# A change to a kernel

A Trainium2 kernel in raw Bass. Each change is traced through the code before it is run; then its result is given, and at the end why.

## The inputs

From the reference program:

~~~python
kernel_name = 'mk_seq_preln_d2_jaxref_r8_e67c14'
~~~

The reference program's inputs, by name, type and shape:

~~~text
L0_attn_tokens: float32 [8, 256, 128]
L0_attn_Wq: float32 [128, 256]
L0_attn_Wkv: float32 [128, 1280]
L0_attn_Wout: float32 [1024, 128]
L0_ffn_w_gate: int32 [384, 128]
L0_ffn_w_up: int32 [384, 128]
L0_ffn_w_down: int32 [128, 384]
L1_attn_W: float32 [128]
L1_attn_U: float32 [128]
L1_attn_time_mix_k: float32 [1, 1, 128]
L1_attn_time_mix_v: float32 [1, 1, 128]
L1_attn_time_mix_r: float32 [1, 1, 128]
L1_attn_Wk: float32 [128, 128]
L1_attn_Wv: float32 [128, 128]
L1_attn_Wr: float32 [128, 128]
L1_attn_Wo: float32 [128, 128]
L1_ffn_router_w: float32 [128, 8]
L1_ffn_router_b: float32 [8]
L1_ffn_w1: float32 [8, 128, 512]
L1_ffn_b1: float32 [8, 512]
L1_ffn_w2: float32 [8, 512, 128]
L1_ffn_b2: float32 [8, 128]
~~~

## The kernel

This version passes the check below. Parts that the changes do not touch are left out, as marked.

~~~python
from contextlib import ExitStack
import concourse.bass as bass
from concourse import mybir
F32 = mybir.dt.float32
BF16 = mybir.dt.bfloat16
I32 = mybir.dt.int32
U32 = mybir.dt.uint32
ALU = mybir.AluOpType
ACT = mybir.ActivationFunctionType
AX = mybir.AxisListType
P = 128
BATCH, T = 8, 256
TOKENS = BATCH * T
TILES = TOKENS // P
TPB = T // P
LN_EPS = 1e-5
HEADS, DK, DV = 16, 16, 64
PAIRS = HEADS // 2
NORM_FLOOR = 1e-24
RSQRT_MAGIC = float(0x5F3759DF)
class At:
# ... lines 22 to 25 left out
    def count(self, per, k=0):
        n = self.c * per + k
        return max(n, 0) if isinstance(self.i, int) else self.i * (2 * per) + n
    def half(self, per, k=0):
        return self.i * per + (self.c // 2 * per + k)
class Chain:
    def __init__(self, eng, sem, base=0):
        self.eng, self.sem, self.base, self.n = eng, sem, base, 0
# ... lines 34 to 37 left out
    def wait(self):
        self.eng.wait_ge(self.sem, self.base + self.n)
    def __call__(self, ins):
        self.done(ins)
        self.wait()
# ... lines 43 to 49 left out
def rsqrt(nc, link, y, x, a, yi, xi):
    rsqrt_guess(nc, link, yi, xi)
    for _ in range(3):
        rsqrt_step(nc, link, y, x, a)
QUADS = HEADS // 4
GROUPS_QK = HEADS // 8
def attention_phase(nc, x_in, Wq, Wkv, Wout, ident_in, pick_in, sel_in, halves_in, x_res, sem_of, load_next, prepare_next, ahead, wkv):
    with ExitStack() as ctx:
        def sb(name, shape, dt=F32):
            return ctx.enter_context(nc.sbuf_tensor("at_" + name, shape, dt))
        def bank(name, shape=(P, 512)):
# ... lines 61 to 68 stand in the diff
        pick = sb("pick", [P, 3, 32])
        sel_f32 = sb("sel_f32", [3 * HEADS, PAIRS, P])
        sel = sb("sel", [3 * HEADS, PAIRS, P], BF16)
        ident16 = sb("ident16", [P, P], BF16)
        stats = sb("stats", [P, TILES, 6])
        mv = sb("mv", [P, TILES, 2])
        rstd = sb("rstd", [P, TILES])
# ... lines 76 to 78 left out
        xnT = [sb(f"xnT{i}", [P, T]) for i in range(2)]
# ... lines 80 to 88 left out
        OUT, QK, VS = slice(0, 32), slice(32, 96), slice(96, 128)
        z, zx, zy, za = (sb("z" + n, [P, 128]) for n in ("", "x", "y", "a"))
        r_qk = [sb(f"r_qk{i}", [P, TPB, 2, HEADS]) for i in range(3)]
        r4 = [sb(f"r4{i}", [P, TPB, HEADS]) for i in range(3)]
        key_factor = [sb(f"key_factor{i}", [P, TPB, HEADS]) for i in range(2)]
        norm, th, inv_n, f = (sb(n, [P, TPB, HEADS]) for n in ("norm", "th", "inv_n", "f"))
        f_rest = sb("f_rest", [P, TPB, HEADS])
        f_parts = sb("f_parts", [P, TPB, P], BF16)
        fT = sb("fT", [3 * HEADS, T], BF16)
        sim = [bank(f"sim{i}", (P, 2, 512)) for i in range(2)]
        av = bank("av")
        m0, m1, m2 = (bank(f"misc{i}") for i in range(3))
# ... lines 101 to 108 stand in the diff
        ns_done, ns_copied, nst_done, ns_read = sem("ns_done"), sem("ns_copied"), sem("nst_done"), sem("ns_read")
        v_done, v_ready, vsum_ready, v_scaled = sem("v_done"), sem("v_ready"), sem("vsum_ready"), sem("v_scaled")
        key_factor_ready = sem("key_factor_ready")
# ... lines 112 to 115 left out
        bc_done, on_ready = sem("bc_done"), sem("on_ready")
        out_done, x1_ready = sem("out_done"), sem("x1_ready")
        dve_chain, pool_chain = sem("dve_chain"), sem("pool_chain")
# ... lines 119 to 139 stand in the diff
        def _(pe):
            mm = nc.tensor.matmul
            def transpose_x(b, bank):
                pe.wait_ge(xn_ready, b + 1)
                for t in range(TPB):
                    last = nc.tensor.transpose(bank[:, t * P:(t + 1) * P], xn[:, t, :], ident[:, :])
                last.then_inc(tx_done, 1)
            def project_qk(b, s, bank):
                pe.wait_ge(xT_ready, b + 1)
                for g in range(GROUPS_QK):
                    last = mm(bank[:, g * T:(g + 1) * T], w_qk[:, s, g, :], xnT[b % 2][:, :], start=True, stop=True)
# ... lines 151 to 157 stand in the diff
                if out_of is not None:
                    pe.wait_ge(osq_ready, QUADS * (out_of + 1))
                    turns += (0, 1)
                if qk_of is not None:
# ... lines 162 to 186 left out
            def values(Q):
# ... lines 188 to 192 left out
                for half in range(2):
                    pe.wait_ge(attn_ready, 2 * Q + half + 1)
# ... lines 195 to 223 left out
            def slot(b):
# ... lines 225 to 260 left out
                if far:
                    pe.wait_ge(v_ready, 4 * (b + 1) + 4)
                    transpose_x(b + 2, m0)
                if old:
                    pe.wait_ge(ns_read, b + 2)
                    output(b - 2, m1)
                attend(4 * b + 3)
# ... lines 268 to 279 stand in the diff
            project_v(0, 1, m2)
            transpose_norms(1, m1)
            pe.wait_ge(v_ready, 1)
            project_v(0, 2, m0)
# ... lines 284 to 288 left out
            pe.wait_ge(ns_read, 1)
# ... lines 290 to 294 left out
            pe.wait_ge(w_out_loaded, 16)
# ... lines 296 to 337 left out
            ahead.down(pe, 1, y_bank)
            ahead.gate(pe, 2, 0, g_bank)
            pe.wait_ge(ns_read, BATCH + 2)
            output(last, m1)
            ahead.gate(pe, 2, 1, g_bank)
# ... lines 343 to 349 stand in the diff
                    act.wait_ge(v_done, 4 * (b - 1))
                nc.scalar.copy(xnT[b % 2][:, :], bank[:, 0:T]).then_inc(xT_ready, 1)
            def copy_v(b, j, bank):
# ... lines 353 to 355 left out
                if b:
                    act.wait_ge(vsum_ready, 2 * (b - 1) + j // 2 + 1)
                t, half = j // 2, slice(j % 2 * 512, (j % 2 + 1) * 512)
                nc.scalar.copy(v_raw[b % 2][:, t, half], bank[:, :])
                nc.scalar.activation(sq_v[:, t, half], bank[:, :], ACT.Square).then_inc(v_ready, 1)
# ... lines 361 to 381 left out
            def copy_ob(Q):
# ... lines 383 to 386 left out
                nc.scalar.copy(ob[b % 3][:, 2 * n:2 * n + 2, :], av[:, :].rearrange("p (s t) -> p s t", s=2)).then_inc(ob_ready, 1)
# ... lines 388 to 390 left out
            def copy_norms(n, bank):
# ... lines 392 to 394 left out
                nc.scalar.copy(squares[:, :], bank[:, 0:T]).then_inc(ns_copied, 1)
            def copy_fT(b, bank):
# ... lines 397 to 399 left out
                nc.scalar.copy(fT[:, :], bank[0:3 * HEADS, :].bitcast(BF16)[:, 0:T]).then_inc(fT_ready, 1)
# ... lines 401 to 404 left out
            def slot(b):
# ... lines 406 to 418 left out
                if far:
                    copy_xT(b + 2, m0)
                if nxt:
                    attend(4 * b + 3)
                if far:
                    keep_qk(b + 2, 0, m0)
# ... lines 425 to 432 stand in the diff
            copy_norms(1, m1)
            copy_v(0, 1, m2)
            copy_v(0, 2, m0)
            copy_v(0, 3, m2)
            relu(0)
            copy_xT(1, m0)
            keep_qk(1, 0, m1)
            keep_qk(1, 1, m2)
            for b in range(BATCH):
                if b == LAST - 1:
                    act.wait_ge(wkv.loaded, 160)
# ... lines 444 to 468 left out
        def _(dve):
# ... lines 470 to 521 left out
            def slot(b):
# ... lines 523 to 552 left out
                if b == LAST - 1:
                    first_statistics(0)
            def first_statistics(c):
                dve.wait_ge(x1_ready, 2 * c + 2)
                ahead.statistics(link, ahead.of_ffn, c * TPC, c)
# ... lines 558 to 565 stand in the diff
                    link.done(v.bn_aggr(mv[:, t, :], stats[:, t, :]))
                link.wait()
# ... lines 568 to 580 stand in the diff
            for b in range(BATCH):
                slot(b)
            o, last = LAST - 1, LAST
            scale_ob(o, 0, of_last[0])
            scale_ob(o, 1, of_last[1])
            ahead.hidden(dve, 0, 0, u_bank)
# ... lines 587 to 610 left out
            ahead.inverse_deviations(link, ahead.of_mix, 2 * TPC, 3 * TPC, ahead.ln_ready)
            residual(last, m1)
        @block.gpsimd
# ... lines 614 to 619 stand in the diff
            pool.wait_ge(ident_loaded, 16)
            g.tensor_copy(ident16[:, :], ident[:, :]).then_inc(consts_ready, 1)
            pool.wait_ge(picks_loaded, 48)
# ... lines 623 to 630 left out
            def inverse_norms(n, out_of, qk_of):
                pool.wait_ge(ns_read, n)
                if qk_of is not None:
                    pool.wait_ge(vsum_ready, 2 * qk_of + 2)
# ... lines 635 to 643 left out
                if qk_of is not None:
                    r = r_qk[qk_of % 3]
                    squared = zy[:, QK].rearrange("p (m h e) -> p m e h", h=4, e=2)
                    link(g.tensor_tensor(r[:, :, :, :].rearrange("p t s (g e h) -> p (t s g) e h", e=2, h=4), squared, squared, ALU.mult))
                    g.tensor_tensor(key_factor[qk_of % 2][:, :, :], r[:, :, 1, :],
                                    zy[:, VS].rearrange("p (t h) -> p t h", t=TPB), ALU.mult).then_inc(key_factor_ready, 1)
                    link.done(g.tensor_tensor(r4[qk_of % 3][:, :, :], r[:, :, 0, :], r[:, :, 0, :], ALU.mult))
                if out_of is not None:
# ... lines 652 to 654 left out
                    g.tensor_tensor(norm[:, :, :], z[:, OUT].rearrange("p (t h) -> p t h", t=TPB), fy, ALU.mult).then_inc(n_ready, 1)
                    link.done(g.tensor_tensor(inv_n[:, :, :], fy, r_qk[out_of % 3][:, :, 0, :], ALU.mult))
                link.wait()
# ... lines 658 to 667 left out
            def slot(b):
                nxt = b + 1 <= LAST
                square_ob(4 * b)
                square_ob(4 * b + 1)
                inverse_norms(b + 2, b - 1 if b else None, b + 1 if nxt else None)
                square_ob(4 * b + 2)
# ... lines 674 to 680 stand in the diff
                slot(b)
            inverse_norms(BATCH + 2, LAST, None)
            factors(LAST)
CHUNKS = 4
TPC = TILES // CHUNKS
CW = TPC * P
HIDDEN = 384
HB = HIDDEN // P
INT_SCALE = 1.0 / 127.0
class FfnInputs:
    def __init__(self, ctx, nc):
# ... lines 692 to 694 left out
        self.ident = ctx.enter_context(nc.sbuf_tensor("ff_ident", [P, P], F32))
        self.loaded, self.w_ready = (ctx.enter_context(nc.semaphore(n)) for n in ("ff_loaded", "ff_w_ready"))
    def load(self, sp, w_gate_t, w_up_t, w_down_t, ident_in):
        sp.dma_start(self.w_int[:, 0, :], w_gate_t).then_inc(self.loaded, 16)
        sp.dma_start(self.w_int[:, 1, :], w_up_t).then_inc(self.loaded, 16)
        sp.dma_start(self.w_int[:, 2, :].rearrange("p (k d) -> p k d", k=HB),
                     w_down_t.rearrange("(k p) d -> p k d", p=P)).then_inc(self.loaded, 16)
        sp.dma_start(self.ident[:, :], ident_in).then_inc(self.loaded, 16)
    def dequantise(self, pool, g):
        pool.wait_ge(self.loaded, 64)
# ... lines 705 to 709 left out
class WkvInputs:
    def __init__(self, ctx, nc):
        def sb(name, shape):
            return ctx.enter_context(nc.sbuf_tensor("wk_" + name, shape, F32))
        self.w = {m: sb("w_" + m, [P, P]) for m in ("k", "v", "r", "o")}
        self.w_old = {m: sb("w_old_" + m, [P, P]) for m in MIX}
        self.ident, self.minus = sb("ident", [P, P]), sb("minus", [P, P])
        self.cols, self.keep = sb("cols", [P, 5]), sb("keep", [P, 3])
        self.minus_u = sb("minus_u", [P, 1])
        self.loaded, self.prepared = (
            ctx.enter_context(nc.semaphore("wk_" + n)) for n in ("loaded", "prepared"))
# ... lines 721 to 723 left out
        for m, src in zip(("k", "v", "r", "o"), weights_t):
# ... lines 725 to 737 left out
EXPERTS, EXPERT_HIDDEN, CAPACITY = 8, 512, 320
SLOTS = EXPERTS * CAPACITY
KB = EXPERT_HIDDEN // P
# ... lines 741 to 751 left out
class MoeInputs:
    def __init__(self, ctx, nc):
        def sb(name, shape):
            return ctx.enter_context(nc.sbuf_tensor("mo_" + name, shape, F32))
        self.ident, self.tri32 = sb("ident", [P, P]), sb("tri32", [P, P])
        self.iota, self.tokens = sb("iota", [P, EXPERTS]), sb("tokens", [P, TILES])
        self.rw, self.rb = sb("rw", [P, EXPERTS]), sb("rb", [P, EXPERTS])
        self.b1_rows, self.b2 = sb("b1_rows", [EXPERTS * KB, P]), sb("b2", [P, EXPERTS * P])
# ... lines 760 to 764 left out
        self.blank_ready, self.emptied, self.zeroed = (
            ctx.enter_context(nc.semaphore("mo_" + n)) for n in ("blank_ready", "emptied", "zeroed"))
        self.consts_loaded, *self.w1_loaded = (ctx.enter_context(nc.semaphore(n)) for n in ("mo_consts", "mo_w1_0", "mo_w1_1"))
        self.w2_loaded = [ctx.enter_context(nc.semaphore(f"mo_w2_{i}")) for i in range(2)]
    def load(self, sp, a):
        for dst, src in ((self.ident[:, :], a["c_ident"]), (self.rw[:, :], a["router_w"]), (self.tri32[:, :], a["tri"]),
                         (self.iota[:, :], a["iota"]), (self.tokens[:, :], a["tokens"]),
                         (self.rb[:, :], a["router_b"].partition_broadcast(P)),
                         (self.b1_rows[:, :], a["b1"].rearrange("e (k p) -> (e k) p", p=P)),
                         (self.b2[:, :], a["b2"].rearrange("e d -> (e d)").partition_broadcast(P))):
# ... lines 775 to 798 left out
class Ahead:
    def __init__(self, ctx, nc, ffn, x_res):
        def sb(name, shape):
            return ctx.enter_context(nc.sbuf_tensor("ah_" + name, shape, F32))
        def sem(name):
            return ctx.enter_context(nc.semaphore("ah_" + name))
        self.nc, self.ffn, self.x_res = nc, ffn, x_res
        self.xf, self.xfT = sb("xf", [P, TPC, P]), [sb(f"xfT{i}", [P, CW]) for i in range(2)]
# ... lines 807 to 814 left out
        self.gate_done, self.silu_ready, self.up_done, self.h_ready = (
            sem("gate_done"), sem("silu_ready"), sem("up_done"), sem("h_ready"))
# ... lines 817 to 824 left out
    def transpose(self, src, xt, done):
        for a in range(TPC):
            last = self.nc.tensor.transpose(xt[:, a * P:(a + 1) * P], src(a), self.ffn.ident[:, :])
        last.then_inc(done, 1)
# ... lines 829 to 834 left out
    def gate(self, pe, c, k, bank):
        pe.wait_ge(self.xfT_ready, c + 1)
        if HB * c + k:
            pe.wait_ge(self.silu_ready, HB * c + k)
        self.nc.tensor.matmul(bank, self.ffn.w_gu[:, 0, k * P:(k + 1) * P], self.xfT[c % 2][:, :], start=True,
                              stop=True).then_inc(self.gate_done, 1)
    def up(self, pe, c, k, bank):
        pe.wait_ge(self.xfT_ready, c + 1)
        if HB * c + k:
            pe.wait_ge(self.h_ready, HB * c + k)
        self.nc.tensor.matmul(bank, self.ffn.w_gu[:, 1, k * P:(k + 1) * P], self.xfT[c % 2][:, :], start=True,
                              stop=True).then_inc(self.up_done, 1)
    def down(self, pe, c, bank):
        pe.wait_ge(self.h_ready, HB * c + HB)
        if c:
            pe.wait_ge(self.xf_added, c)
        for a in range(TPC):
            for k in range(HB):
                done = self.nc.tensor.matmul(bank[:, a * P:(a + 1) * P], self.h[:, k, a * P:(a + 1) * P], self.ffn.w_dn[:, k, :],
                                             start=k == 0, stop=k == HB - 1)
        done.then_inc(self.down_done, 1)
# ... lines 856 to 866 left out
    def normalize_w(self, act, c):
        act.wait_ge(self.ln_ready, c + 1)
        if c:
            act.wait_ge(self.tw_done, c)
        self.normalize(lambda a: self.xw[:, a, :], c, self.of_mix, 2 * c * TPC, self.xw_ready)
# ... lines 872 to 886 left out
    def hidden(self, dve, c, k, bank):
        dve.wait_ge(self.silu_ready, HB * c + k + 1)
        dve.wait_ge(self.up_done, HB * c + k + 1)
        if c:
            dve.wait_ge(self.down_done, c)
        self.nc.vector.tensor_tensor(self.h[:, k, :], self.silu[k][:, :], bank, ALU.mult).then_inc(self.h_ready, 1)
# ... lines 893 to 909 left out
    def inverse_deviations(self, link, t, first, end, done):
        nc = self.nc
        var, rstd, a = (t[n][:, first:end] for n in ("var", "rstd", "a"))
        link.wait()
        link(nc.vector.tensor_scalar(var, t["mv"][:, first:end, 1], LN_EPS, None, ALU.add))
        rsqrt(nc, link, rstd, var, a, rstd.bitcast(I32), var.bitcast(I32))
        self.shifts(t, first, end, done)
# ... lines 917 to 919 left out
class RouteState:
    def __init__(self, ctx, nc):
        def sb(name, shape, dt=F32):
            return ctx.enter_context(nc.sbuf_tensor("ro_" + name, shape, dt))
# ... lines 924 to 926 left out
def mid_phase(nc, ahead, wkv, moe, state, x_res, sem_of, load_next):
    with ExitStack() as ctx:
        def sb(name, shape, dt=F32):
            return ctx.enter_context(nc.sbuf_tensor("mi_" + name, shape, dt))
        def bank(name):
            return ctx.enter_context(nc.psum_tensor("mi_" + name, [P, 512], F32))
        sem = sem_of("mi")
        NB = CW // T
        LAST = CHUNKS - 1
# ... lines 936 to 951 left out
        tri, ones = sb("tri", [P, P], BF16), sb("ones", [P, P], BF16)
        low_iota, bound = (sb(n, [P, EXPERTS]) for n in ("low_iota", "bound"))
        slot_base, one_row, centring, rwc = (
            sb("slot_base", [P, EXPERTS]), sb("one_row", [1, P]), sb("centring", [P, P]), sb("rwc", [P, EXPERTS]))
# ... lines 956 to 961 left out
        mask = sb("mask", [P, TILES, EXPERTS], BF16)
# ... lines 963 to 967 left out
        xt, g_bank, u_bank, d_bank, v_bank, r_bank, yf_bank, yw_bank = (
            bank(n) for n in ("xt", "g", "u", "d", "v", "r", "yf", "yw"))
        ROUTED = ((0, 2 * TPC), (2 * TPC, 3 * TPC), (3 * TPC, TILES))
        def route_bank(r):
            first, end = ROUTED[r]
            bank_of = u_bank if r == len(ROUTED) - 1 else g_bank
            return bank_of[:, 0:(end - first) * EXPERTS].rearrange("p (t e) -> p t e", e=EXPERTS)
# ... lines 975 to 979 left out
        pp_ready, sums_ready, v_used, totals = sem("pp_ready"), sem("sums_ready"), sem("v_used"), sem("totals")
        u_ready, e_ready = sem("u_ready"), sem("e_ready")
        gate_part, log_gate, gated = sem("gate_part"), sem("log_gate"), sem("gated")
        log_ready, inv_ready, scaled_ready, rw_ready, out_done, xw_added = (
            sem("log_ready"), sem("inv_ready"), sem("scaled_ready"), sem("rw_ready"), sem("out_done"), sem("xw_added"))
        var_ready, log_var, seed_ready = sem("var_ready"), sem("log_var"), sem("seed_ready")
        logits_done, shifted, exp_ready = sem("logits_done"), sem("shifted"), sem("exp_ready")
        mask_ready, counts_done, routed = sem("mask_ready"), sem("counts_done"), sem("routed")
# ... lines 988 to 995 left out
        def _(sp):
            load_next(sp)
        @block.gpsimd
        def _(pool):
# ... lines 1000 to 1021 left out
        def _(pe):
            mm = nc.tensor.matmul
# ... lines 1024 to 1042 left out
            def project_k(c):
                pe.wait_ge(wkv.prepared, 9)
                pe.wait_ge(ahead.prepared, 3)
                pe.wait_ge(xwT_ready, c + 1)
                if c:
                    pe.wait_ge(u_ready, 4 * c)
                project("k", c, d_bank).then_inc(k_done, 1)
            def subtract_max(c):
                pe.wait_ge(pp_ready, c + 1)
                mm(by_batch(d_bank), minus[:, :], pp[:, :, 0:T], start=False, stop=True, skip_group_check=True).then_inc(d_done, 1)
# ... lines 1053 to 1061 left out
            def gate(c, k, bank):
                pe.wait_ge(ahead.xfT_ready, c + 1)
                pe.wait_ge(ahead.silu_ready, HB * c + max(k - 1, 0))
                mm(bank[:, :], ahead.ffn.w_gu[:, 0, k * P:(k + 1) * P], ahead.xfT[c % 2][:, :], start=True,
                   stop=True).then_inc(ahead.gate_done, 1)
# ... lines 1067 to 1073 stand in the diff
                pe.wait_ge(rw_ready, c + 1)
                if c:
                    pe.wait_ge(xw_added, c)
                else:
                    pe.wait_ge(ahead.silu_ready, HB * CHUNKS)
# ... lines 1079 to 1081 left out
            def centre():
                pe.wait_ge(consts, 10)
                pe.wait_ge(ahead.silu_ready, HB * CHUNKS)
                mm(g_bank[:, 0:EXPERTS], centring[:, :], rwt[:, :], start=True, stop=True).then_inc(centred, 1)
            def logit(c):
                pe.wait_ge(rwc_ready, 1)
                pe.wait_ge(xmT_ready, c + 1)
                if c == LAST:
                    pe.wait_ge(ahead.h_ready, HB * CHUNKS)
                elif c > 1:
                    pe.wait_ge(routed, group_of(c))
                at = c * TPC - ROUTED[group_of(c)][0]
# ... lines 1094 to 1111 stand in the diff
            project_v(0)
            project_r(0)
            up(2, 0, u_bank)
            up(2, 1, yf_bank)
            project_k(1)
# ... lines 1117 to 1122 left out
            gate(3, 2, g_bank)
            ahead.down(pe, 2, yf_bank[:, :])
            output(0)
            project_r(1)
            up(3, 0, u_bank)
            centre()
# ... lines 1129 to 1161 stand in the diff
                act.wait_ge(ahead.ln_ready, c + 3)
                ahead.normalize(lambda a: rows[:, c * TPC + a, 0:P], c, ln, (2 * c + 3) * TPC, xm_ready)
            def copy_m(c):
# ... lines 1165 to 1167 left out
                nc.scalar.copy(xmT[:, :], xt[:, :]).then_inc(xmT_ready, 1)
            def weigh(c, half):
# ... lines 1170 to 1172 left out
                if c and half:
                    act.wait_ge(totals, c)
                elif c:
                    act.wait_ge(sums_ready, 2 * c)
                for n, (scale, bias) in enumerate(((1.0, below), (-1.0, above))):
                    if c:
                        act.wait_ge(e_ready, 4 * (c - 1) + 2 * half + n + 1)
                    nc.scalar.activation(full(u[2 * half + n]), by_batch(d_bank), ACT.Relu, scale=scale, bias=bias).then_inc(u_ready, 1)
                for n, dst in enumerate(exps):
                    act.wait_ge(u_ready, 4 * c + 2 * half + n + 1)
                    nc.scalar.activation(dst, full(u[2 * half + n]), ACT.Exp, scale=-1.0).then_inc(e_ready, 1)
# ... lines 1184 to 1189 left out
            def invert(c):
                act.wait_ge(totals, c + 1)
# ... lines 1192 to 1196 left out
            def gate(c):
                act.wait_ge(r_done, c + 1)
                if c:
                    act.wait_ge(log_gate, c)
                nc.scalar.activation(soft[:, :], r_bank[:, :], ACT.Abs).then_inc(gate_part, 1)
                act.wait_ge(gate_part, 3 * c + 1)
                nc.scalar.activation(soft[:, :], soft[:, :], ACT.Exp, scale=-1.0).then_inc(gate_part, 1)
                act.wait_ge(gate_part, 3 * c + 2)
                nc.scalar.activation(soft[:, :], soft[:, :], ACT.Ln, bias=1.0).then_inc(gate_part, 1)
# ... lines 1206 to 1208 left out
            def exp_logits(r):
                n = ROUTED[r][1] - ROUTED[r][0]
                act.wait_ge(shifted, r + 1)
                if r:
                    act.wait_ge(routed, r)
                nc.scalar.activation(expd[:, 0:n, :], logits[:, 0:n, :], ACT.Exp).then_inc(exp_ready, 1)
# ... lines 1215 to 1225 left out
            for k, bank_of in enumerate((g_bank, yw_bank, g_bank)):
                ahead.silu_of(act, 3, k, bank_of[:, :])
            nc.scalar.preload_act_table_set("natural_log_exp_and_others")
            weigh(1, 0)
            weigh(1, 1)
            act.wait_ge(centred, 1)
# ... lines 1232 to 1239 stand in the diff
            normalize_m(0)
            weigh(2, 0)
# ... lines 1242 to 1254 stand in the diff
            seeds(2)
            gate(3)
            normalize_m(2)
            invert(3)
            open_gate(3)
            exp_logits(1)
# ... lines 1261 to 1265 left out
        def _(dve):
# ... lines 1267 to 1273 left out
            def add_output(c):
                dve.wait_ge(out_done, c + 1)
                ahead.add(c, yw_bank[:, :], xw_added)
                dve.wait_ge(xw_added, c + 1)
                ahead.statistics(link, ln, (2 * c + 3) * TPC, c)
                ahead.averages(link, ln, *norm_columns(c)).then_inc(var_ready, 1)
            def inverse_deviations(c):
                first, end = norm_columns(c)
                var, rstd, a, y = ln["mv"][:, first:end, 1], ln["rstd"][:, first:end], ln["a"][:, first:end], seed[:, first:end]
                dve.wait_ge(seed_ready, c + 1)
                link(stt(a, var, LN_EPS, y, ALU.add, ALU.mult))
                link(stt(a, a, -0.5, y, ALU.mult, ALU.mult))
                link(stt(rstd, a, 1.5, y, ALU.add, ALU.mult))
                ahead.shifts(ln, first, end, ahead.ln_ready)
            def running_max(c):
                dve.wait_ge(k_done, c + 1)
                if c:
                    dve.wait_ge(d_done, c)
                for b in range(NB):
                    done = v.tensor_tensor_scan(pp[:, b, 1:T + 1], decay[:, 1:2].to_broadcast([P, T]), by_batch(d_bank)[:, b, :],
                                                MIN_P, ALU.add, ALU.max)
# ... lines 1295 to 1301 stand in the diff
                for n, src in enumerate((ev, e2b)):
                    for b in range(NB):
                        done = v.tensor_tensor_scan(sums[:, n, b, 1:T + 1], e1b[:, b, :], src[:, b, :], 0.0, ALU.mult, ALU.add)
# ... lines 1305 to 1310 stand in the diff
                dve.wait_ge(sums_ready, 2 * c + 2)
                link(tt(past[:, :, :, :], sums[:, :, :, 0:T], e1[:, :, :].unsqueeze(1).to_broadcast([P, 2, NB, T]), ALU.mult))
                dve.wait_ge(v_used, c + 1)
                tt(total_of[:, :, :, :], past[:, :, :, :], here[:, :, :, :], ALU.add).then_inc(totals, 1)
            def gate(c):
                dve.wait_ge(gate_part, 3 * c + 3)
                stt(r_bank[:, :], r_bank[:, :], 0.0, soft[:, :], ALU.min, ALU.subtract).then_inc(log_gate, 1)
            def finish(c):
                dve.wait_ge(inv_ready, c + 1)
                dve.wait_ge(totals, c + 1)
                tt(scaled[:, :, :, :], total_of[:, :, :, :], inv_den[:, :, :].unsqueeze(1).to_broadcast([P, 2, NB, T]),
                   ALU.mult).then_inc(scaled_ready, 1)
                dve.wait_ge(scaled_ready, c + 1)
                link(stt(full(q), scaled[:, 1, :, :], -2.0, scaled[:, 0, :, :], ALU.add, ALU.mult))
                dve.wait_ge(gated, c + 1)
                if c:
                    dve.wait_ge(out_done, c)
                stt(full(rw), full(q), -1.0, by_batch(r_bank), ALU.mult, ALU.mult).then_inc(rw_ready, 1)
            def shape_of(r):
                return [P, ROUTED[r][1] - ROUTED[r][0], EXPERTS]
            def shift(r):
# ... lines 1332 to 1341 left out
                tt(own, own, top[:, 0:n].unsqueeze(2).to_broadcast(shape), ALU.subtract).then_inc(shifted, 1)
                dve.wait_ge(shifted, r + 1)
            def choose(r):
# ... lines 1345 to 1359 left out
                tt(mask[:, first:end, :], hot[:, 0, 0:n, :], hot[:, 1, 0:n, :], ALU.add).then_inc(mask_ready, 1)
# ... lines 1361 to 1371 left out
            def place(r):
                first, end = ROUTED[r]
                n, shape = end - first, shape_of(r)
                own = lambda t: t[:, 0:n, :]
                both = [P, 2, n, EXPERTS]
                dve.wait_ge(counts_done, r + 1)
                link(tt(own(over), route_bank(r), bound[:, :].unsqueeze(1).to_broadcast(shape), ALU.is_gt))
                link(stt(own(slot), own(over), FAR, route_bank(r), ALU.mult, ALU.add))
                link(tt(prod[:, :, 0:n, :], hot[:, :, 0:n, :], own(slot).unsqueeze(1).to_broadcast(both), ALU.mult))
                link(v.reduce_sum(place_of[:, :, 0:n], prod[:, :, 0:n, :], AX.X))
                v.tensor_copy(put[:, :, first:end], place_of[:, :, 0:n]).then_inc(routed, 1)
                dve.wait_ge(routed, r + 1)
# ... lines 1384 to 1389 left out
            total(0)
            ahead.hidden(dve, 2, 0, u_bank[:, :])
            gate(0)
            ahead.hidden(dve, 2, 1, yf_bank[:, :])
            running_max(1)
            ahead.hidden(dve, 2, 2, u_bank[:, :])
# ... lines 1396 to 1426 stand in the diff
            finish(3)
# ... lines 1428 to 1435 stand in the diff
            place(2)
def moe_phase(nc, inputs, state, a, out, x_res, sem_of):
    with ExitStack() as ctx:
        def sb(name, shape, dt=F32):
            return ctx.enter_context(nc.sbuf_tensor("mo_" + name, shape, dt))
        def bank(name):
            return ctx.enter_context(nc.psum_tensor("mo_" + name, [P, 512], F32))
        sem = sem_of("mo")
        slots, answers, emptied, zeroed = inputs.slots, inputs.answers, inputs.emptied, inputs.zeroed
        ident, b1_rows, b2, w1, w2 = inputs.ident, inputs.b1_rows, inputs.b2, inputs.w1, inputs.w2
        consts_loaded, w1_loaded, w2_loaded = inputs.consts_loaded, inputs.w1_loaded, inputs.w2_loaded
        SLOT_TILES, HALF, PAIR, RING = SLOTS // P, P // 2, 5, 6
        LAST = EXPERTS - 1
# ... lines 1449 to 1451 left out
        to, gate = sb("to", [P, SLOT_TILES], U32), sb("gate", [P, SLOT_TILES])
# ... lines 1453 to 1457 left out
        h_bank = [bank(f"h{k}") for k in range(KB)]
        part_banks = bank("y0"), bank("y1"), slot_banks[1], slot_banks[0]
        scattered = state.scattered
        b1_done, b1_ready = sem("b1_done"), sem("b1_ready")
# ... lines 1462 to 1467 left out
        CONSTS = 16 * 8
# ... lines 1469 to 1475 left out
        def buffer(e, n):
            t, at, r, _ = parts(e)[n]
# ... lines 1478 to 1493 left out
        def _(sp):
            sp.wait_ge(scattered, 16 * 2 * TILES)
# ... lines 1496 to 1498 left out
            for e in range(EXPERTS - 2):
                sp.wait_ge(up_done, KB * (e + 1))
# ... lines 1501 to 1510 left out
        def _(pool):
# ... lines 1512 to 1515 left out
            for e in range(EXPERTS):
                for n, (t, at, r, _) in enumerate(parts(e)):
# ... lines 1518 to 1524 left out
                    if at and e == LAST:
# ... lines 1526 to 1528 left out
                    g.indirect_dma_start(answers, bass.IndirectOffsetOnAxis(index, 0), rows, None, bounds_check=2 * TOKENS - 1,
                                         oob_is_err=False).then_inc(out_sem, 16)
# ... lines 1531 to 1538 stand in the diff
            def transpose_slots(g):
                pe.wait_ge(xe_loaded[g], 16)
                if g > 1:
                    pe.wait_ge(xeT_ready, g - 1)
                for n in range(GROUP):
                    last = nc.tensor.transpose(slot_banks[g % 2][:, n * P:(n + 1) * P], row_of(g * GROUP + n)[:, 0:P], ident[:, :])
                last.then_inc(te_done, 1)
            def up(e):
                pe.wait_ge(w1_loaded[e % 2], 16 * (e // 2 + 1))
                pe.wait_ge(xeT_ready, -(-(e + 1) * CAPACITY // (GROUP * P)))
                for k in range(KB):
                    if e:
                        pe.wait_ge(gelu_ready, KB * (e - 1) + k + 1)
                    mm(h_bank[k][:, 0:CAPACITY], w1[e % 2][:, k * P:(k + 1) * P], xeT[:, e * CAPACITY:(e + 1) * CAPACITY],
                       start=True, stop=True).then_inc(up_done, 1)
            def down(e):
                pe.wait_ge(w2_loaded[e % 2], 16 * (e // 2 + 1))
                for n, (_, at, r, slot) in enumerate(parts(e)):
                    part = 3 * e + n
                    if part > 3:
                        pe.wait_ge(part_read, part - 3)
                    elif part > 1:
                        pe.wait_ge(xeT_ready, GROUPS)
                    for k in range(KB):
                        if n == 0:
                            pe.wait_ge(gelu_ready, KB * e + k + 1)
# ... lines 1565 to 1573 stand in the diff
            up(1)
# ... lines 1575 to 1584 stand in the diff
            act.wait_ge(b1_done, 1)
            nc.scalar.copy(b1[:, :], h_bank[0][:, 0:EXPERTS * KB]).then_inc(b1_ready, 1)
            act.wait_ge(b1_ready, 1)
            for e in range(EXPERTS):
                if e > 1:
                    act.wait_ge(part_done, 3 * (e - 1))
                for k in range(KB):
                    act.wait_ge(up_done, KB * e + k + 1)
                    nc.scalar.activation(hT[e % 2][:, k, :], h_bank[k][:, 0:CAPACITY], ACT.Gelu,
                                         bias=b1[:, KB * e + k:KB * e + k + 1]).then_inc(gelu_ready, 1)
# ... lines 1595 to 1600 left out
        def _(dve):
# ... lines 1602 to 1610 left out
            for dst, first in ((gate, P), (to, P + EXPERTS)):
                own = dst[:, :].rearrange("p (i n) -> p i n", n=PAIR)
                for at, r, tiles, odd in ((0, P, (0, 2), 0), (0, HALF, (2, 3), 0), (HALF, HALF, (2, 3), 1), (0, P, (3, 5), 1)):
                    columns = xe[at:at + r, first + odd:first + odd + (EXPERTS // 2) * step].rearrange("p (i n) -> p i n", n=step)
# ... lines 1615 to 1618 left out
            v.tensor_copy(to_half[HALF:P, :], to[HALF:P, PAIR * (LAST // 2) + 2:PAIR * (LAST // 2) + 3]).then_inc(meta_read, 1)
# ... lines 1620 to 1644 left out
def attention_consts(np):
# ... lines 1646 to 1654 left out
    half = (np.arange(P) // DK) % 2
    halves = np.stack([1 - half, half], 1).astype(np.float32)
    return {"ident": np.eye(P, dtype=np.float32), "pick": pick, "sel": sel, "halves": halves}
def two_layer_program(nc, a, out):
    with ExitStack() as ctx:
        def sem_of(phase):
            return lambda name: ctx.enter_context(nc.semaphore(f"{phase}_{name}"))
        x_res = ctx.enter_context(nc.sbuf_tensor("x_res", [P, TILES * P], F32))
        moe = {n: a["L1_ffn_" + n] for n in ("router_w", "router_b", "w1", "b1", "w2", "b2")}
        moe.update(c_ident=a["ident"], iota=a["iota"], tri=a["tri"], tokens=a["tokens"])
        ffn_inputs, wkv_inputs = FfnInputs(ctx, nc), WkvInputs(ctx, nc)
        ahead = Ahead(ctx, nc, ffn_inputs, x_res)
# ... lines 1667 to 1678 left out
                        a["ident"], a["pick"], a["sel"], a["halves"], x_res, sem_of, load_ffn_and_wkv, prepare, ahead, wkv_inputs)
# ... lines 1680 to 1702 left out
~~~

## The check

Each version is built for the chip and then run in the instruction-level simulator with its race detector on. The run must end, and the outputs must be finite and agree with the reference within bounds. A version can fail by a data race, a semaphore race, a deadlock, NaN or inf, wrong values, a read of memory that it has not written, or a refusal by the build. The simulator fills memory that was never written with NaN and refuses most reads of bytes that still belong to an earlier tile.

## Change 1, to the kernel above

~~~diff
--- before.py
+++ after.py
@@ -61,8 +61,10 @@
             return ctx.enter_context(nc.psum_tensor("at_" + name, list(shape), F32))
         sem = sem_of("at")
         V = HEADS * DV
+        w_q, w_kv = sb("w_q", [P, HEADS * DK]), sb("w_kv", [P, HEADS * (DK + DV)])
         w_qk = sb("w_qk", [P, 2, GROUPS_QK, P])
-        w_v = sb("w_v", [P, V])
+        w_v = w_kv[:, :].rearrange("p (h d) -> p h d", h=HEADS)[:, :, DK:DK + DV]
+        idle = sb("idle", [P, 512])
         w_out = sb("w_out", [P, PAIRS, P])
         ident = sb("ident", [P, P])
         halves = sb("halves", [P, 2])
@@ -101,8 +103,10 @@
         xt, g_bank, u_bank, y_bank = (sim[j // 2][:, j % 2, :] for j in range(4))
         of_last = (av[:, :], m0[:, :], m2[:, :], av[:, :])
         of_end = (av[:, :], m2[:, :], m0[:, :], av[:, :])
-        x_loaded = [sem(f"x_loaded{i}") for i in range(4)]
-        w_qk_loaded, w_v_loaded, w_out_loaded = sem("w_qk_loaded"), sem("w_v_loaded"), sem("w_out_loaded")
+        X_PARTS = (0, TPB), (TPB, 3 * TPB), (3 * TPB, 5 * TPB), (5 * TPB, TILES)
+        x_loaded = [sem(f"x_loaded{i}") for i in range(len(X_PARTS))]
+        w_q_loaded, w_kv_loaded, w_out_loaded = sem("w_q_loaded"), sem("w_kv_loaded"), sem("w_out_loaded")
+        idle_ready, w_qk_ready = sem("idle_ready"), sem("w_qk_ready")
         ident_loaded, picks_loaded, consts_ready = sem("ident_loaded"), sem("picks_loaded"), sem("consts_ready")
         xn_ready, tx_done, xT_ready = sem("xn_ready"), sem("tx_done"), sem("xT_ready")
         qk_done, qk_ready = sem("qk_done"), sem("qk_ready")
@@ -119,21 +123,16 @@
         block = ctx.enter_context(nc.Block())
         x_tiles = x_in.rearrange("b t d -> (b t) d").rearrange("(a p) d -> p a d", p=P)
         xr = x_res[:, :].rearrange("p (a d) -> p a d", a=TILES)
-        kv_view = Wkv.rearrange("p (h e) -> p h e", h=HEADS)
-        Q4 = TILES // 4
         LAST = BATCH - 1
         @block.sync
         def _(sp):
-            sp.dma_start(xr[:, 0:Q4, :], x_tiles[:, 0:Q4, :]).then_inc(x_loaded[0], 16)
+            def load_x(n):
+                first, end = X_PARTS[n]
+                sp.dma_start(xr[:, first:end, :], x_tiles[:, first:end, :]).then_inc(x_loaded[n], 16)
+            load_x(0)
             sp.dma_start(ident[:, :], ident_in).then_inc(ident_loaded, 16)
-            for s, src in enumerate((Wq.rearrange("p (h d) -> p h d", h=HEADS), kv_view[:, :, 0:DK])):
-                for g in range(GROUPS_QK):
-                    for p in range(2):
-                        at = 8 * g + 4 * p
-                        sp.dma_start(w_qk[:, s, g, :].rearrange("p (h e d) -> p h e d", e=2, d=DK)[:, :, p, :],
-                                     src[:, at:at + 4, :]).then_inc(w_qk_loaded, 16)
-            for n in range(1, 4):
-                sp.dma_start(xr[:, n * Q4:(n + 1) * Q4, :], x_tiles[:, n * Q4:(n + 1) * Q4, :]).then_inc(x_loaded[n], 16)
+            for n in range(1, len(X_PARTS)):
+                load_x(n)
             sp.dma_start(w_out[:, :, :], Wout.rearrange("(s p) n -> p s n", p=P)).then_inc(w_out_loaded, 16)
             load_next(sp)
         @block.tensor
@@ -151,7 +150,7 @@
                 last.then_inc(qk_done, 1)
             def project_v(b, j, bank):
                 t, half = j // 2, j % 2
-                mm(bank[:, :], xnT[b % 2][:, t * P:(t + 1) * P], w_v[:, half * 512:(half + 1) * 512],
+                mm(bank[:, :], xnT[b % 2][:, t * P:(t + 1) * P], w_v[:, half * 8:(half + 1) * 8, :],
                    start=True, stop=True).then_inc(v_done, 1)
             def norms(out_of, qk_of, bank):
                 turns = ()
@@ -268,12 +267,16 @@
                 if far:
                     project_qk(b + 2, 0, m0)
                     project_qk(b + 2, 1, m2)
+            pe.wait_ge(idle_ready, 1)
+            for _ in range(3):
+                mm(av[:, :], idle[:, 0:P], idle[:, :], start=True, stop=True)
             pe.wait_ge(ident_loaded, 16)
             transpose_x(0, m0)
-            pe.wait_ge(w_qk_loaded, 16 * 8)
+            pe.wait_ge(w_qk_ready, GROUPS_QK)
             project_qk(0, 0, m1)
+            pe.wait_ge(w_qk_ready, 2 * GROUPS_QK)
             project_qk(0, 1, m2)
-            pe.wait_ge(w_v_loaded, 16)
+            pe.wait_ge(w_kv_loaded, 16)
             project_v(0, 0, m0)
             pe.wait_ge(picks_loaded, 48)
             norms(None, 0, m1)
@@ -343,7 +346,9 @@
             ahead.gate(pe, 2, 2, g_bank)
         @block.scalar
         def _(act):
-            act.dma_start(w_v[:, :].rearrange("p (h d) -> p h d", h=HEADS), kv_view[:, :, DK:DK + DV]).then_inc(w_v_loaded, 16)
+            act.dma_start(w_q[:, :], Wq).then_inc(w_q_loaded, 16)
+            act.dma_start(w_kv[:, :], Wkv).then_inc(w_kv_loaded, 16)
+            nc.scalar.preload_act_table_set("exp_and_others")
             def copy_xT(b, bank):
                 act.wait_ge(tx_done, b + 1)
                 if b > 1:
@@ -425,8 +430,14 @@
                     keep_qk(b + 2, 1, m2)
                 if b:
                     tanh(b - 1)
+            for s, (w, loaded, width) in enumerate(((w_q, w_q_loaded, DK), (w_kv, w_kv_loaded, DK + DV))):
+                act.wait_ge(loaded, 16)
+                columns = w[:, :].rearrange("p (g e h d) -> p g h e d", e=2, h=4, d=width)
+                for n in range(GROUPS_QK):
+                    nc.scalar.copy(w_qk[:, s, n, :].rearrange("p (h e d) -> p h e d", h=4, e=2),
+                                   columns[:, n, :, :, 0:DK]).then_inc(w_qk_ready, 1)
+            copy_xT(0, m0)
             act.wait_ge(picks_loaded, 48)
-            copy_xT(0, m0)
             keep_qk(0, 0, m1)
             keep_qk(0, 1, m2)
             copy_v(0, 0, m0)
@@ -558,8 +569,9 @@
                 link.done(ahead.averages(link, ahead.of_ffn, c * TPC, (c + 1) * TPC))
             def x_stats(first, end):
                 for t in range(first, end):
-                    if t % Q4 == 0:
-                        dve.wait_ge(x_loaded[t // Q4], 16)
+                    for n, (at, _) in enumerate(X_PARTS):
+                        if t == at:
+                            dve.wait_ge(x_loaded[n], 16)
                     link.done(v.bn_stats(stats[:, t, :], xr[:, t, :]))
                 link.wait()
                 for t in range(first, end):
@@ -568,13 +580,28 @@
                 var, r = ln_var[:, first:end], rstd[:, first:end]
                 link(v.tensor_scalar(var, mv[:, first:end, 1], LN_EPS, None, ALU.add))
                 rsqrt(nc, link, r, var, ln_a[:, first:end], r.bitcast(I32), var.bitcast(I32))
-            x_stats(0, Q4)
+            def first_factors():
+                dve.wait_ge(vsum_ready, 2)
+                at = slice(QK.start, VS.stop)
+                x, y, a = zx[:, at], zy[:, at], za[:, at]
+                link.wait()
+                dve.wait_ge(ns_read, 1)
+                link(v.tensor_scalar(x, z[:, at], NORM_FLOOR, None, ALU.max))
+                rsqrt(nc, link, y, x, a, y.bitcast(I32), x.bitcast(I32))
+                r = r_qk[0]
+                squared = zy[:, QK].rearrange("p (m h e) -> p m e h", h=4, e=2)
+                link(v.tensor_tensor(r[:, :, :, :].rearrange("p t s (g e h) -> p (t s g) e h", e=2, h=4), squared, squared, ALU.mult))
+                v.tensor_tensor(key_factor[0][:, :, :], r[:, :, 1, :], zy[:, VS].rearrange("p (t h) -> p t h", t=TPB),
+                                ALU.mult).then_inc(key_factor_ready, 1)
+                link(v.tensor_tensor(r4[0][:, :, :], r[:, :, 0, :], r[:, :, 0, :], ALU.mult))
+            x_stats(0, TPB)
             normalize_x(0)
+            x_stats(TPB, TILES)
             normalize_x(1)
-            x_stats(Q4, TILES)
             read_norms(1, None, 0, m1)
             reduce_v(0, 0)
             reduce_v(0, 1)
+            first_factors()
             square(0)
             scale_v(0, 0)
             scale_v(0, 1)
@@ -614,6 +641,7 @@
         def _(pool):
             g = nc.gpsimd
             link = Chain(pool, pool_chain)
+            g.memset(idle[:, :], 0.0).then_inc(idle_ready, 1)
             for dst, src in ((halves[:, :], halves_in), (pick[:, :, :], pick_in), (sel_f32[:, :, :], sel_in)):
                 pool.dma_start(dst, src).then_inc(picks_loaded, 16)
             g.memset(f_parts[:, :, :], 0.0).then_inc(consts_ready, 1)
@@ -674,7 +702,6 @@
                 if b:
                     factors(b - 1)
                 square_ob(4 * b + 3)
-            inverse_norms(1, None, 0)
             for b in range(BATCH):
                 if b == LAST - 1:
                     prepare_next(pool, nc.gpsimd)
@@ -1067,7 +1094,10 @@
             def up(c, k, bank):
                 if bank is yf_bank and formed(c - 1):
                     pe.wait_ge(xf_added, c)
-                pe.wait_ge(ahead.h_ready, HB * c + max(k - 1, 0))
+                if bank is yw_bank:
+                    pe.wait_ge(xw_added, c - 2)
+                else:
+                    pe.wait_ge(ahead.h_ready, HB * c + max(k - 1, 0))
                 mm(bank[:, :], ahead.ffn.w_gu[:, 1, k * P:(k + 1) * P], ahead.xfT[c % 2][:, :], start=True,
                    stop=True).then_inc(ahead.up_done, 1)
             def output(c):
@@ -1094,18 +1124,29 @@
                 for a in range(TPC):
                     last = mm(route_bank(group_of(c))[:, at + a, :], xmT[:, a * P:(a + 1) * P], rwc[:, :], start=True, stop=True)
                 last.then_inc(logits_done, 1)
+            def count_before(r):
+                first, end = ROUTED[r]
+                n = end - first
+                pe.wait_ge(shifted, r + 1)
+                pe.wait_ge(mask_ready, r)
+                place = route_bank(r)
+                mm(place, one_row[0:1, :], slot_base[0:1, :].unsqueeze(1).to_broadcast([1, n, EXPERTS]), start=True, stop=False)
+                for t in range(first):
+                    mm(place, ones[:, :], mask[:, t:t + 1, :].to_broadcast([P, n, EXPERTS]), start=False, stop=False)
             def count(r):
                 first, end = ROUTED[r]
                 n = end - first
                 pe.wait_ge(mask_ready, r + 1)
                 place = route_bank(r)
-                mm(place, one_row[0:1, :], slot_base[0:1, :].unsqueeze(1).to_broadcast([1, n, EXPERTS]), start=True, stop=False)
                 mm(place, tri[:, :], mask[:, first:end, :], start=False, stop=False)
-                for t in range(end - 1):
-                    at = max(t - first + 1, 0)
+                for t in range(first, end - 1):
+                    at = t - first + 1
                     last = mm(place[:, at:n, :], ones[:, :], mask[:, t:t + 1, :].to_broadcast([P, n - at, EXPERTS]),
                               start=False, stop=t == end - 2)
                 last.then_inc(counts_done, 1)
+            def stay_busy(n):
+                for _ in range(n):
+                    mm(yw_bank[:, :], moe.ident[:, :], ahead.xfT[0][:, :], start=True, stop=True)
             project_k(0)
             subtract_max(0)
             transpose_w(1)
@@ -1129,33 +1170,36 @@
             transpose_m(0)
             logit(0)
             up(3, 1, yf_bank)
+            up(3, 2, yw_bank)
             transpose_w(2)
+            project_k(2)
             project_v(2)
-            project_k(2)
-            up(3, 2, u_bank)
             subtract_max(2)
             ahead.down(pe, 3, yf_bank[:, :])
             output(1)
             project_r(2)
             transpose_m(1)
             logit(1)
+            stay_busy(2)
             transpose_w(3)
+            project_k(3)
+            count_before(0)
+            count(0)
             project_v(3)
-            project_k(3)
+            subtract_max(3)
             output(2)
-            subtract_max(3)
-            count(0)
             project_r(3)
             transpose_m(2)
             logit(2)
+            pe.wait_ge(totals, LAST + 1)
+            stay_busy(2)
+            count_before(1)
             output(3)
             count(1)
             transpose_m(3)
             logit(3)
+            count_before(2)
             count(2)
-            pe.wait_ge(routed, len(ROUTED))
-            for _ in range(8):
-                mm(d_bank[:, :], moe.ident[:, :], ahead.xfT[0][:, :], start=True, stop=True)
         @block.scalar
         def _(act):
             def normalize_m(c):
@@ -1232,8 +1276,8 @@
             nc.scalar.copy(rwc[:, :], g_bank[:, 0:EXPERTS]).then_inc(rwc_ready, 1)
             copy_m(0)
             seeds(0)
+            ahead.normalize_w(act, 2)
             gate(1)
-            ahead.normalize_w(act, 2)
             ahead.copy_w(act, 2, xt[:, :])
             invert(1)
             open_gate(1)
@@ -1242,13 +1286,13 @@
             weigh(2, 1)
             copy_m(1)
             seeds(1)
-            gate(2)
             ahead.normalize_w(act, 3)
             ahead.copy_w(act, 3, xt[:, :])
+            exp_logits(0)
+            normalize_m(1)
+            gate(2)
             invert(2)
             open_gate(2)
-            exp_logits(0)
-            normalize_m(1)
             weigh(3, 0)
             weigh(3, 1)
             copy_m(2)
@@ -1295,7 +1339,7 @@
                     if b < NB - 1:
                         link.done(done)
                 done.then_inc(pp_ready, 1)
-            def states(c):
+            def states(c, between=None):
                 dve.wait_ge(e_ready, 4 * c + 2)
                 dve.wait_ge(v_done, c + 1)
                 link(tt(full(ev), full(e2b), by_batch(v_bank), ALU.mult))
@@ -1305,6 +1349,8 @@
                         if b < NB - 1:
                             link.done(done)
                     done.then_inc(sums_ready, 1)
+                    if n == 0 and between:
+                        between()
             def total(c):
                 dve.wait_ge(e_ready, 4 * c + 4)
                 tt(here[:, 0, :, :], e2, by_batch(v_bank), ALU.mult).then_inc(v_used, 1)
@@ -1396,31 +1442,28 @@
             finish(0)
             add_ffn(2)
             add_output(0)
-            states(1)
-            inverse_deviations(0)
+            states(1, lambda: inverse_deviations(0))
             total(1)
             ahead.hidden(dve, 3, 0, u_bank[:, :])
             gate(1)
             ahead.hidden(dve, 3, 1, yf_bank[:, :])
-            ahead.hidden(dve, 3, 2, u_bank[:, :])
+            ahead.hidden(dve, 3, 2, yw_bank[:, :])
             running_max(2)
             finish(1)
             add_ffn(3)
             add_output(1)
             dve.wait_ge(consts, 10)
-            states(2)
-            inverse_deviations(1)
-            total(2)
-            gate(2)
+            states(2, lambda: inverse_deviations(1))
             shift(0)
-            finish(2)
-            running_max(3)
             choose(0)
             softmax(0)
             place(0)
+            total(2)
+            gate(2)
+            running_max(3)
+            finish(2)
             add_output(2)
-            states(3)
-            inverse_deviations(2)
+            states(3, lambda: inverse_deviations(2))
             total(3)
             gate(3)
             shift(1)
@@ -1428,8 +1471,8 @@
             choose(1)
             add_output(3)
             softmax(1)
+            place(1)
             inverse_deviations(3)
-            place(1)
             shift(2)
             choose(2)
             softmax(2)
@@ -1531,8 +1574,6 @@
         @block.tensor
         def _(pe):
             mm = nc.tensor.matmul
-            pe.wait_ge(consts_loaded, CONSTS)
-            nc.tensor.transpose(h_bank[0][:, 0:EXPERTS * KB], b1_rows[:, :], ident[0:EXPERTS * KB, 0:EXPERTS * KB]).then_inc(b1_done, 1)
             def stay_busy(n):
                 for _ in range(n):
                     mm(h_bank[1][:, :], ident[:, :], x_res[:, 0:512], start=True, stop=True)
@@ -1565,9 +1606,11 @@
                         done = mm(part_banks[part % 4][at:at + r, 0:P], hT[e % 2][:, k, slot:slot + r], w2[e % 2][:, k, :],
                                   start=k == 0, stop=k == KB - 1)
                     done.then_inc(part_done, 1)
+            pe.wait_ge(consts_loaded, CONSTS)
+            nc.tensor.transpose(h_bank[0][:, 0:EXPERTS * KB], b1_rows[:, :], ident[0:EXPERTS * KB, 0:EXPERTS * KB]).then_inc(b1_done, 1)
+            stay_busy(2)
+            transpose_slots(0)
             pe.wait_ge(b1_ready, 1)
-            stay_busy(3)
-            transpose_slots(0)
             up(0)
             transpose_slots(1)
             transpose_slots(2)
@@ -1575,10 +1618,12 @@
             transpose_slots(3)
             transpose_slots(4)
             down(0)
-            for e in range(1, EXPERTS):
-                if e < LAST:
-                    up(e + 1)
+            for e in range(1, LAST - 1):
+                up(e + 1)
                 down(e)
+            down(LAST - 1)
+            up(LAST)
+            down(LAST)
         @block.scalar
         def _(act):
             nc.scalar.preload_act_table_set("gelu_and_others")
~~~

### Trace

1. Hunks in order.
- Attention buffers: `w_q` [P,256], `w_kv` [P,1280] and `idle` [P,512] are new. `w_v` becomes a strided view of `w_kv`.
- `X_PARTS` replaces `Q4`. `w_q_loaded`, `w_kv_loaded`, `idle_ready` and `w_qk_ready` are new. SP loads x in parts of 2, 4, 4 and 6 tiles.
- `project_v` reads a 3-D slice. PE runs three idle matmuls into `av`. ACT loads the weights and packs `w_qk`.
- DVE: statistics are split at `TPB`, and `first_factors` replaces Pool's `inverse_norms(1, None, 0)`. Pool gets a memset of `idle`.
- Mid phase: `up(3, 2)` moves to `yw_bank`, `count` is split, `stay_busy` writes `yw_bank`, the queues of PE, ACT and DVE are reordered, and the tail of eight matmuls goes.
- MoE: the b1 transpose moves, and `down(6)` now precedes `up(7)`.

2. Does packing give the old `w_qk`? Formerly heads 8g+4p to 8g+4p+3 went to `(h e d)` at e=p. Now `"p (g e h d) -> p g h e d"` with e=2, h=4 takes head 8g+4e+h to (h,e). For g=1, e=1, h=2 that is head 14 both ways. Widths are 16·16=256 and 16·80=1280, and `0:DK` picks K. The four copies bump `w_qk_ready` on one engine. PE waits 2 before s=0 and 4 before s=1, so every block is written before it is read.

3. `w_v[:, half * 8:(half + 1) * 8, :]` is [P,8,64], step 80 between heads: 512 columns, fp32, one bank. Half 1 gives V columns of heads 8 to 15, as before. The output is written as 2-D `bank[:, :]` against a 3-D moving operand. Element counts agree. Whether the builder insists on equal ranks is not shown, which stays a small risk. `pe.wait_ge(w_kv_loaded, 16)` precedes the first use.

4. Idle matmuls: Pool's memset increments `idle_ready`, and PE waits 1. `av` has no earlier user in the phase, and later attention writes come from the same PE queue.

5. X statistics: t=0 waits part 0; t=2, 6, 10 wait parts 1 to 3. `normalize_x(0)` needs tiles 0 and 1, covered by `x_stats(0, TPB)`. `normalize_x(1)` follows `x_stats(TPB, TILES)`. Each semaphore carries one DMA's 16, so no shared-count hazard arises.

6. `first_factors`: are its operands written? `z[:, 32:128]` comes from `read_norms(1...)` (waited by `ns_read` 1) and, for the VS columns, `reduce_v` (waited by `vsum_ready` 2). `r` viewed as (t s g) e h is 8·2·4=64 elements, equal to QK. VS is 32, equal to TPB·HEADS.

7. Can Pool's next `inverse_norms(2, None, 1)` collide on `zx`, `zy`, `za`? It starts with `pool.wait_ge(ns_read, n)`, n=2. That increment is a later DVE one, and the last `link(...)` of `first_factors` has waited for `r4`, behind `key_factor` in the strict FIFO. `key_factor_ready` now rises from two engines, 1 by DVE and 2 by Pool, but Pool's is behind `ns_read` 2, so the order is fixed. Pool's first read of `r_qk[0]` comes with `ns_read` 3.

8. `up(3, 2, yw_bank)`: the bank held gate (3,1), then `output(0)`, which waits `silu_ready` 12. `up` waits `xw_added` ≥ 1, the increment of the add that read output 0. Next, `output(1)` waits `rw_ready` 2 and `xw_added` 1, the latter already met; could it overwrite before `hidden(3, 2)` reads? `ahead.down(pe, 3, ...)` stands before it and waits `h_ready` 3·3+3=12, which is that hidden's increment. The overwrite is held off.

9. First `stay_busy(2)`, after `logit(1)`: output 1 may still be read by `add_output(1)`? `logit(1)` waits `xmT_ready` 2, from a transpose of chunk 1 after its residual add; `transpose_m`'s own wait is left out, but `seeds`/router data depend on that add. The second is likewise after chunk 2, and `pe.wait_ge(totals, LAST + 1)` follows `add_output(2)` on DVE outright. `moe.ident`: PE passed `consts` 10 in `centre`; Pool's wait behind that count is left out. `xfT[0]` is last written for chunk 2.

10. `count_before`: for r=0 it waits `shifted` 1, then sums nothing earlier. r=1 waits `shifted` 2 and `mask_ready` 1, with masks 0 to 7 from `choose(0)`; r=2 waits `mask_ready` 2, with masks 0 to 11. `count` keeps t from first to end-2, at = 1 to n-1, so the set of terms is unchanged. The opening start=True covers all n·8 columns. Between `count_before(1)` and `count(1)` only `output(3)` runs, in `yw_bank`; the PSUM page of the Trainium skill says a start clears only its own bank, so the partial sum in `g_bank` survives. `logit(2)` had waited `routed` 1 before reusing `g_bank`, and `logit(3)` in `u_bank` waits `h_ready` 12. `shift`'s bank reads are left out; its increment is on the last subtraction.

11. Deadlock, chunk 1: DVE `states(1)` pauses for `seed_ready` 1. ACT needs `copy_m(0)`, PE needs `transpose_m(0)` after `output(0)`, whose add preceded `states(1)`. `normalize_w(2)` then waits `ln_ready` 3, given inside the pause. No loop.

12. Chunk 2: `place(0)` waits `counts_done` 1. PE reaches `count(0)` after `project_k(3)`, needing `xwT_ready` 4: ACT `copy_w(3)`, `normalize_w(3)`, `ln_ready` 4 from the pause in `states(2)`. `softmax(0)` needs `exp_logits(0)`, right after `copy_w(3)`. ACT `gate(2)` waits `r_done` 3, already issued, and `invert(2)` waits for `total(2)` after `place(0)`. `project_v(3)` needs `total(2)`, and sits behind `count(0)`. That chain runs forward.

13. `copy_w(3)` lost `gate(2)`'s wait on `r_done` 3 ahead of it. Does it overwrite `xwT` under `project_r(2)`? It copies the result of `transpose_w(3)`, queued after `project_r(2)`, and the TensorE page says matmuls complete in program order.

14. Chunk 3: `totals` 4 needs `weigh(3, ·)`, `subtract_max(3)` and, in the pause, `seeds(2)` behind `transpose_m(2)`; `subtract_max(3)` and `transpose_m(2)` are queued on PE before the wait. `running_max(3)` waits `d_done` 3 before rewriting `pp`. `count_before(1)` needs `shift(1)`, which precedes `finish(3)`. `place(1)` ahead of `inverse_deviations(3)` needs `count(1)`, behind `output(3)` and `choose(1)`, both free of `ln_ready` 6.

15. Tail: the removed matmuls used `d_bank` and signalled nothing; their `routed` wait guarded no shown PE access after it.

16. MoE: `b1_ready` still precedes `up(0)` into `h_bank[0]`; `stay_busy(2)` uses `h_bank[1]` and `transpose_slots(0)` the slot bank. The loop gives up 2 to 6, down 1 to 5, then down 6, up 7, down 7. `down(6)` waits `gelu_ready` 28, from `up(6)`; ACT at e=7 waits `part_done` 18, after `down(5)`. Part 20 waits `part_read` 17, all of expert 5. The part readers are left out, but printed waits form no cycle.

17. Space grows by 8-4=4 KiB in attention; the total cannot be formed.

18. No fault stands. The riskiest new access is `up(3, 2, yw_bank)` with the overwrite by `output(1)`, closed by `pe.wait_ge(self.h_ready, HB * c + HB)` in `down`. What remains is the rank mismatch of step 3, space, and left-out waits or scratch sharing. The forecast is a pass.

Verdict before the run: it passes the check (chance of passing: 81 in 100).

### Result

The version passed the check. It also gave the right result on a Trainium2 chip.

## Why change 1 passed

A near version deadlocked:

~~~text
DeadlockException: Deadlock detected!
simulate(): machine quiescent with 18 timeline(s) still parked — deadlock:
  Core 0: DVE waits for PE, PE waits for DVE.
  Core 0: DVE is stuck at I-4146 (TensorTensor, kernel.py:1424): mi_counts_done (Sem202) is 0 and must be >= 1. PE I-3592 (Matmult, kernel.py:1144) would add 1, but comes 11 instructions after I-3579, where PE is stuck; 2 more instructions would add to it.
  Core 0: PE is stuck at I-3579 (Matmult, kernel.py:1068): mi_v_used (Sem182) is 2 and must be >= 3. DVE I-4157 (TensorTensor, kernel.py:1356) would add 1, but comes 6 instructions after I-4146, where DVE is stuck; 1 more instruction would add to it.
[cut]
~~~

From that version to this one:

~~~diff
--- before.py
+++ after.py
@@ -1184,7 +1184,7 @@
             transpose_w(3)
             project_k(3)
-            project_v(3)
             count_before(0)
             count(0)
+            project_v(3)
             subtract_max(3)
             output(2)
~~~

The tightest point is chunk 2 on DVE. After `shift(0)` it runs `choose(0)`, `softmax(0)`, `place(0)`, and only then `total(2)`. `place(0)` holds `dve.wait_ge(counts_done, r + 1)`, so PE must finish `count(0)` without anything from `total(2)`.

In this version `count_before(0)` and `count(0)` stand ahead of `project_v(3)` on PE. They need `shifted` 1 and `mask_ready` 1, which DVE gives before `place(0)`.

In the near version `project_v(3)` stands before them. Its message says PE is stuck with `mi_v_used` at 2, needing 3; the missing increment is DVE I-4157, the `.then_inc(v_used, 1)` of `total(2)`. DVE is stuck at I-4146 with `mi_counts_done` at 0, needing 1; the missing increment is PE I-3592, the end of `count(0)`. Each queue holds the other's release behind its own wait.

The body of `project_v` is left out, so its wait on `v_used` is known from the message. The only line that moves between the two versions is `project_v(3)`, and with it behind `count(0)` the deadlock is gone, so the wait is met or missed by its place. The deciding rule, that a queue does not pass a wait it has not met, comes from the code's order and the message. A chip run of the near version: not run.

The trace in hindsight. The forecast was right, and step 12 decided it: "`project_v(3)` needs `total(2)`, and sits behind `count(0)`" names the order that the near version reverses, and the reversal closes the cycle. Its need for `total(2)` rested on a left-out body; the message confirms it.

Step 16 is false: "waits `part_read` 17, all of expert 5". Expert 5 has parts 15, 16 and 17; a count of 17 covers parts 0 to 16, two of its three. The wait suffices for bank 20 % 4 = 0, last used by part 16.

Step 9's first `stay_busy(2)` and its `moe.ident` point rested on left-out lines. The pass settles the operand rank of step 3, the space of step 17 and, in the simulator, the hidden waits; the chip gave the right result.

To carry over. When a change moves a consumer such as `place(0)` ahead of a release such as `total(2)` on one queue, check that the producer of its wait, here `count(0)`, stands on the other queue ahead of every instruction that needs that release.
